# A change to a kernel

A Trainium2 kernel in raw Bass for eight cores. Each change is traced through the code before it is run; then its result is given, and at the end why.

## The inputs

From the reference program:

~~~python
kernel_name = 'mk_prb_d1_jaxref_1024_64761f'
def setup_inputs(seed: int = 0):
    np.random.seed(seed)
    _w = jnp.asarray
    def _L0_attn_setup():
        import jax, jax.numpy as jnp
        import numpy as np
        key = jax.random.key(seed)
        ks = jax.random.split(key, 5)
        B, T, D = (4, 4096, 1024)
        x = jax.random.normal(ks[0], (B, T, D), dtype=jnp.float32)
        Wqkv = jax.random.normal(ks[1], (D, 3 * D), dtype=jnp.float32) * D ** (-0.5)
        bqkv = jax.random.normal(ks[2], (3 * D,), dtype=jnp.float32) * 0.02
        Wout = jax.random.normal(ks[3], (D, D), dtype=jnp.float32) * D ** (-0.5)
        bout = jax.random.normal(ks[4], (D,), dtype=jnp.float32) * 0.02
        return {'x': x, 'Wqkv': Wqkv, 'bqkv': bqkv, 'Wout': Wout, 'bout': bout}
    _L0_attn_in = _L0_attn_setup()
    def _L0_ffn_setup():
        import jax, jax.numpy as jnp
        import numpy as np
        D_IN, D_HID = (1024, 4096)
        def _ternary(key, shape):
            return jax.random.randint(key, shape, -1, 2).astype(jnp.float32)
        def _tlin(x, w, s):
            return jnp.einsum('bsi,oi->bso', x, w) * s
        key = jax.random.key(seed)
        ks = jax.random.split(key, 12)
        inv = lambda fan: 1.0 / np.sqrt(fan).astype(np.float32)
        return {'x': jax.random.normal(ks[0], (4, 2048, D_IN), dtype=jnp.float32), 'w1_w': _ternary(ks[1], (D_HID, D_IN)), 'w1_s': jax.random.uniform(ks[2], (D_HID,), dtype=jnp.float32) * inv(D_IN), 'w2_w': _ternary(ks[3], (D_HID, D_IN)), 'w2_s': jax.random.uniform(ks[4], (D_HID,), dtype=jnp.float32) * inv(D_IN), 'h1_w': _ternary(ks[5], (D_HID, D_HID)), 'h1_s': jax.random.uniform(ks[6], (D_HID,), dtype=jnp.float32) * inv(D_HID), 'h2_w': _ternary(ks[7], (D_HID, D_HID)), 'h2_s': jax.random.uniform(ks[8], (D_HID,), dtype=jnp.float32) * inv(D_HID), 'w3_w': _ternary(ks[9], (D_IN, D_HID)), 'w3_s': jax.random.uniform(ks[10], (D_IN,), dtype=jnp.float32) * inv(D_HID)}
    _L0_ffn_in = _L0_ffn_setup()
    _d = {
        "L0_attn_x": _L0_attn_in["x"],
        "L0_attn_Wqkv": _L0_attn_in["Wqkv"],
        "L0_attn_bqkv": _L0_attn_in["bqkv"],
        "L0_attn_Wout": _L0_attn_in["Wout"],
        "L0_attn_bout": _L0_attn_in["bout"],
        "L0_ffn_w1_w": _L0_ffn_in["w1_w"],
        "L0_ffn_w1_s": _L0_ffn_in["w1_s"],
        "L0_ffn_w2_w": _L0_ffn_in["w2_w"],
        "L0_ffn_w2_s": _L0_ffn_in["w2_s"],
        "L0_ffn_h1_w": _L0_ffn_in["h1_w"],
        "L0_ffn_h1_s": _L0_ffn_in["h1_s"],
        "L0_ffn_h2_w": _L0_ffn_in["h2_w"],
        "L0_ffn_h2_s": _L0_ffn_in["h2_s"],
        "L0_ffn_w3_w": _L0_ffn_in["w3_w"],
        "L0_ffn_w3_s": _L0_ffn_in["w3_s"],
    }
    _x0 = _d["L0_attn_x"]
    _d["L0_attn_x"] = jax.random.normal(jax.random.fold_in(jax.random.key(seed), 1), (4, 4096, 1024), dtype=_x0.dtype)
    del _x0
    return _d
~~~

## The kernel

This version passes the check below. Parts that the changes do not touch are left out, as marked.

~~~python
import numpy as np
import ml_dtypes
import concourse.bass as bass
import concourse.mybir as mybir
from concourse.bass_utils import run_bass_kernel_spmd
from contextlib import ExitStack
F32 = mybir.dt.float32
BF16 = mybir.dt.bfloat16
F16 = mybir.dt.float16
AF = mybir.ActivationFunctionType
ALU = mybir.AluOpType
B, T, D, H = 4, 4096, 1024, 4096
NCORES = 8
TT = 1024
DC = D // 128
HC = H // 128
# ... lines 17 to 22 stand in the diff
OPERAND = [
    {1: 0, 2: 2, 3: 5, 4: 6, 5: 1, 6: 3, 7: 4},
    {1: 7, 2: 9, 3: 10, 4: 3, 5: 8, 6: 0, 7: 1},
# ... lines 26 to 29 left out
NR = 9
class Ring:
# ... lines 32 to 34 left out
    def add(self, key):
        self.at[key] = len(self.items)
        self.items.append(key)
def ring_order():
    ring = Ring()
    for i in range(4):
        for kind in ("k", "q", "v"):
# ... lines 42 to 44 left out
    for t in range(2):
        for u in range(16):
            ring.add(("w1", t, u))
            ring.add(("w2", t, u))
            if t == 0 and u >= WO_FROM:
                ring.add(("wo",) + divmod(u - WO_FROM, 4))
        for g in range(NG):
            for part in ("S1", "A11", "A21", "A22", "A12"):
                ring.add((part, t, g))
# ... lines 54 to 88 stand in the diff
    x_hbm = nc.dram_tensor("x_fm", [D, T], F32, kind="ExternalInput").ap()
    wqkv = nc.dram_tensor("wqkv_t", [12, 128, 2048], F32, kind="ExternalInput").ap()
    wout = nc.dram_tensor("wout_t", [4, 128, 2048], F32, kind="ExternalInput").ap()
    w1 = nc.dram_tensor("w1_t", [16, 128, 2048], F32, kind="ExternalInput").ap()
    w2 = nc.dram_tensor("w2_t", [16, 128, 2048], F32, kind="ExternalInput").ap()
# ... lines 94 to 96 left out
    consts = nc.dram_tensor("consts", [128, 168], F32, kind="ExternalInput").ap()
    ones_h = nc.dram_tensor("ones_bf", [128, 128], BF16, kind="ExternalInput").ap()
# ... lines 99 to 101 left out
    RING = ring_order()
    PLACE, BEFORE = psum_order()
    with ExitStack() as ctx:
        en = ctx.enter_context
        cst = en(nc.sbuf_tensor("cst", [128, 168], F32))
        ones_sb = en(nc.sbuf_tensor("ones_sb", [128, 128], BF16))
        kv_acc = en(nc.sbuf_tensor("kv_acc", [128, 8], F32))
        kvp = en(nc.sbuf_tensor("kvp", [128, 8], F32))
        blk = en(nc.sbuf_tensor("blk", [128, 11 * 8192], F16))
        ring = en(nc.sbuf_tensor("ring", [128, NR * 2048], F16))
        ta = en(nc.sbuf_tensor("ta", [128, 512], F32))
        tb = en(nc.sbuf_tensor("tb", [128, 512], F32))
        tu = en(nc.sbuf_tensor("tu", [128, 512], F32))
        ps = en(nc.psum_tensor("ps", [128, 4096], F32))
        BK, BV, BO, S1C, S2C, H1C, H2C, S3C = 8, 16, 24, 32, 64, 96, 128, 160
        def block(b, lo=0, n=8192):
            return blk[:, b * 8192 + lo:b * 8192 + lo + n]
        def chunk(b, c, n=1):
            return block(b, c * 512, n * 512)
        def f32_at(b, lo, n):
            return block(b, lo // 2, 2 * n).bitcast(F32)
# ... lines 123 to 128 stand in the diff
        rstd_b = f32_at(5, 8192, TT)
        rq_b = f32_at(5, 12288, TT)
        rstdn_b = f32_at(6, 0, TT)
        prod = f32_at(6, 4096, TT)
        qbuf = [block(7), block(8)]
        xn_buf = [block(9), block(10)]
        xo = [f32_at(10, j * 4096, TT) for j in range(4)]
        sil = [ta[:, :].bitcast(F16), tb[:, :].bitcast(F16)]
        pt = [f32_at(1, j * 2048, 512) for j in range(8)]
        ot = [f32_at(3, j * 2048, 512) for j in range(8)]
        quads = blk[:, :].rearrange("p (b c t) -> p b c t", b=11, c=16)
        def rows(buf, c, n=TT):
# ... lines 141 to 156 stand in the diff
        s_save = sem("s_save")
# ... lines 158 to 186 stand in the diff
            t, g = divmod(G, NG)
            layer = 0 if g < 16 else 1 if g < 32 else 2
            return t, layer, g - LAYER_BASE[layer]
# ... lines 190 to 196 left out
            return t * 12 + layer * 4 + q + 1
        def taken(key):
            kind, i, n = key
# ... lines 200 to 210 stand in the diff
                return s_var, i + 1
            if kind == "w1":
                return s_sil, i * HC + n + 1
            if kind == "w2":
                return s_A, i * HC + n + 1
            return s_add, n + 1
# ... lines 217 to 223 stand in the diff
                return s_mm[kind], i * HC + 2 * n + 2
            if kind == "wo":
                return s_wo, i * DC + 2 * n + 2
# ... lines 227 to 230 left out
        count = [0] * NR
        for pos, (kind, _, _) in enumerate(RING.items):
# ... lines 233 to 235 left out
        def landed(eng, key):
            pos = RING.at[key]
            eng.wait_ge(s_w[pos % NR], fills[pos])
            return slot(pos)
        def weight_source(kind, i, n):
            if kind in ("k", "q", "v"):
                return wqkv[{"q": 0, "k": 4, "v": 8}[kind] + n, :, :]
            if kind in ("w1", "w2", "wo"):
                return {"w1": w1, "w2": w2, "wo": wout}[kind][n, :, :]
            quarter = ("A11", "A21", "A22", "A12").index(kind)
            layer, j = where(n)[1:]
            return (h1, h2, w3)[layer][j * 4 + quarter, :, :]
        def pool_program(po):
# ... lines 249 to 254 stand in the diff
                        po.wait_ge(s_S[2], ring_done(pos - NR)[1])
                po.dma_start(out=slot(pos), in_=weight_source(kind, i, n)).then_inc(s_w[pos % NR], 16)
        def out_rows(j, q):
            return j + (4 if q in (21, 22) else 0)
        Y = [(t, j, q) for t in range(2) for j in range(4) for q in (11, 22, 21, 12)]
        Y_AT = {key: n for n, key in enumerate(Y)}
        def y_place(t, j, q):
# ... lines 262 to 279 stand in the diff
                    sp.wait_ge(s_po[n % 4], 16 * (n // 4))
                sp.dma_start(out=xo[n % 4], in_=x_hbm[c * 128:(c + 1) * 128, t * TT:(t + 1) * TT]
# ... lines 282 to 284 left out
            for n in range(2 * DC):
                t, c = divmod(n, DC)
                sp.wait_ge(s_add, n + 1)
# ... lines 288 to 291 left out
            for j in range(4):
                sp.wait_ge(s_po[j], 64)
            def load_part(n):
                t, j, q = Y[n]
                r, col = y_place(t, j, q)
                sp.dma_start(out=pt[n % 8], in_=part_h[r, col]).then_inc(s_pt[n % 8], 16)
            for t in range(2):
                sp.wait_ge(s_P[7], group_of(t, 1, 15) + 1)
                if t == 0:
                    sp.wait_ge(s_P[2], group_of(0, 1, 15) + 1)
                    sp.dma_start(out=xn_buf[0], in_=xn1_h).then_inc(s_load, 16)
                for n in range(16 * t, 16 * t + 8):
                    load_part(n)
                for n in range(16 * t, 16 * t + 16):
                    _, j, q = Y[n]
                    r, col = y_place(t, j, q)
                    sp.wait_ge(s_y[q], t * 4 + j + 1)
                    sp.dma_start(out=out_h[r, col], in_=ot[n % 8]).then_inc(s_ot[n % 8], 16)
                    if n + 8 < 16 * t + 16:
                        load_part(n + 8)
            for j in range(8):
# ... lines 313 to 323 stand in the diff
                    pe.wait_ge(s_y[11], y_count(last))
# ... lines 325 to 373 stand in the diff
                    pe.wait_ge(s_load, 16)
                for u in range(16):
                    a = landed(pe, ("w1", t, u))
                    b = landed(pe, ("w2", t, u))
# ... lines 378 to 388 stand in the diff
                    if t == 0 and u >= WO_FROM:
                        attention_out(*divmod(u - WO_FROM, 4))
            def attention_out(s, u):
# ... lines 392 to 404 stand in the diff
            def product(k, G, w, first):
                t, layer, j = where(G)
                for kc in range(16):
                    if j == 0 and k in (1, 2, 3):
                        quad = {1: 11, 2: 21, 3: 22}[k]
                        if layer > 0:
                            pe.wait_ge(s_g[quad], t * 32 + LAYER_BASE[layer - 1] + kc + 1)
                        else:
                            pe.wait_ge(s_A, t * HC + 2 * kc + (1 if k == 1 else 2))
                    if j == 0 and k >= 4 and kc % 4 == 0:
                        pe.wait_ge(s_T[{4: 4, 5: 1, 6: 2, 7: 3}[k]], t_count(t, layer, kc // 4))
# ... lines 416 to 419 left out
            def finish(G):
                t, _, g = G // NG, 0, G % NG
# ... lines 422 to 426 left out
            def group(G):
# ... lines 428 to 450 left out
                product(2, G, landed(pe, ("A12", t, g)), False)
                pe.wait_ge(s_b, G + 1)
                pe.wait_ge(s_S[3], G + 1)
# ... lines 454 to 502 stand in the diff
                if t == 1:
                    ac.wait_ge(s_y[21], 4)
                    ac.wait_ge(s_y[12], 4)
                for n in range(HC):
                    v = t * HC + n
# ... lines 508 to 514 stand in the diff
                if layer == 2:
                    return
                n = j if q in (11, 12) else j + 16
                col = (H1C, H2C)[layer] + n
                ac.wait_ge(*after)
                if G == 0 and q == 22:
                    for r in range(4):
                        ac.wait_ge(s_po[r], 64)
                ac.activation(chunk(RESULT[layer][q], j), src, AF.Gelu,
                              scale=cst[:, col:col + 1]).then_inc(s_g[q], 1)
# ... lines 525 to 527 left out
            def group(G):
# ... lines 529 to 532 left out
                ac.wait_ge(s_P[1], G + 1)
                if g > 0:
                    if where(G - 1)[1] < 2:
                        ac.wait_ge(s_g[21], result_count(G - 1))
                    else:
                        ac.wait_ge(s_y[21], y_count(G - 1))
                else:
                    ac.wait_ge(s_A, (t + 1) * HC)
                ac.activation(ta[:, :], bank(1, G), AF.Identity).then_inc(s_a, 1)
# ... lines 542 to 598 stand in the diff
                ve.wait_ge(s_tp, j + 1)
                ve.scalar_tensor_tensor(prod, prod, 1.0, rstdn_b, ALU.mult, ALU.mult,
                                        accum_out=kvp[:, oc:oc + 1]).then_inc(s_tm, 1)
                ve.wait_ge(s_tm, j + 1)
                ve.tensor_add(kv_acc[:, oc:oc + 1], kv_acc[:, oc:oc + 1], kvp[:, oc:oc + 1]).then_inc(s_kv, 1)
            def scale_by_norm(s):
                ve.wait_ge(s_rq, s + 1)
                for oc in range(DC):
                    ve.tensor_mul(rows(qbuf[s], oc), rows(qbuf[s], oc), rq_b).then_inc(s_qs, 1)
            def scale_by_kv():
                ve.wait_ge(s_kv, 4 * DC)
                ve.wait_ge(s_qs, 2 * DC)
                for s in range(2):
                    for oc in range(DC):
                        ve.tensor_scalar(rows(qbuf[s], oc), rows(qbuf[s], oc), kv_acc[:, oc:oc + 1], None,
                                         ALU.mult).then_inc(s_qk, 1)
            def t_sum(n, t, layer, q):
                o = OPERAND[layer]
                count = t_count(t, layer, q)
                if n == 1:
                    out, a, b = o[5], o[5], o[1]
                elif n == 2:
                    ve.wait_ge(s_T[1], count)
                    out, a, b = o[6], o[3], o[5]
                elif n == 3:
                    ve.wait_ge(s_T[2], count)
                    out, a, b = o[7], o[6], o[1]
                else:
                    ve.wait_ge(s_T[2], count)
                    out, a, b = o[4], o[2], o[6]
                ve.tensor_tensor(chunk(out, 4 * q, 4), chunk(a, 4 * q, 4), chunk(b, 4 * q, 4),
                                 ALU.subtract).then_inc(s_T[n], 1)
            def gate(t):
# ... lines 632 to 644 stand in the diff
                    if t == 0 and upper and j < 8:
                        key_value(3, j)
# ... lines 647 to 658 left out
            def attention_out(first):
                for n in range(first, first + 2):
# ... lines 661 to 667 stand in the diff
                if layer < 2:
                    return
                n = Y_AT[(t, j, q)]
                col = S3C + out_rows(j, q)
                ve.wait_ge(*after)
# ... lines 673 to 675 left out
                ve.scalar_tensor_tensor(ot[n % 8], sum_ap, cst[:, col:col + 1], pt[n % 8],
                                        ALU.mult, ALU.add).then_inc(s_y[q], 1)
            def rest_22(G):
# ... lines 679 to 685 left out
                ve.tensor_tensor(tu[:, :], bank(7, G), ta[:, :], ALU.add).then_inc(s_u3, 1)
                ve.wait_ge(s_u3, G + 1)
                ve.tensor_tensor(tu[:, :], bank(5, G), tu[:, :], ALU.add).then_inc(s_c22, 1)
                output(G, 22, tu[:, :], (s_c22, G + 1))
            def rest_21_12(G):
                ve.wait_ge(s_P[4], G + 1)
                ve.tensor_tensor(ta[:, :], bank(4, G), ta[:, :], ALU.add).then_inc(s_c21, 1)
                output(G, 21, ta[:, :], (s_c21, G + 1))
                ve.wait_ge(s_P[3], G + 1)
                ve.tensor_tensor(tb[:, :], bank(3, G), tb[:, :], ALU.add).then_inc(s_c12, 1)
                output(G, 12, tb[:, :], (s_c12, G + 1))
            def group(G):
# ... lines 698 to 706 left out
                ve.tensor_tensor(s1, a21, a22, ALU.add).then_inc(s_S[1], 1)
# ... lines 708 to 712 left out
                ve.tensor_tensor(a11, s1, a11, ALU.subtract).then_inc(s_S[2], 1)
# ... lines 714 to 734 left out
                ve.tensor_tensor(tb[:, :], bank(6, G), ta[:, :], ALU.add).then_inc(s_b, 1)
# ... lines 736 to 743 left out
                ve.tensor_tensor(a12, a12, a11, ALU.subtract).then_inc(s_S[4], 1)
# ... lines 745 to 752 left out
                if g == NG - 1:
                    rest_22(G)
# ... lines 755 to 770 stand in the diff
                    group(t * NG + g)
        with nc.Block() as body:
# ... lines 773 to 778 left out
def _prep_shared(inp):
# ... lines 780 to 783 left out
    def halves(w):
        return w.reshape(2, 16, 128, -1).transpose(1, 0, 2, 3).reshape(w.shape)
# ... lines 786 to 801 left out
    consts = np.zeros((128, 168), np.float32)
# ... lines 803 to 834 left out
~~~

## The check

Each version is built for the chip and then run in the instruction-level simulator with its race detector on. The run must end, and the outputs must be finite and agree with the reference within bounds. A version can fail by a data race, a semaphore race, a deadlock, NaN or inf, wrong values, a read of memory that it has not written, or a refusal by the build. The simulator fills memory that was never written with NaN and refuses most reads of bytes that still belong to an earlier tile.

## Change 1, to the kernel above

~~~diff
--- before.py
+++ after.py
@@ -17,6 +17,9 @@
 EPS = 1e-5
 f32 = np.float32
 TILES = [2, 3, 0, 1]
+PIECES = [(0, 0, 512), (0, 512, 512), (1, 0, 1024), (2, 0, 1024), (3, 0, 1024)]
+QP = (3, 4)
+NORMS = [("k", 0), ("k", 1), ("k", 2), ("k", 3), ("q", 3), ("k", 4), ("q", 4)]
 LAYER_GROUPS = [16, 16, 4]
 LAYER_BASE = [0, 16, 32]
 NG = 36
@@ -54,35 +57,52 @@
     return ring
 def psum_order():
     place, before, last = {}, {}, {}
-    def use(key, p):
-        place[key] = p
-        before[key] = last.get(p)
-        last[p] = key
-    use(("sum", 0, 0), "B")
-    use(("ssq", 0, 0), "C")
-    for i in range(4):
+    def use(key, *banks):
+        place[key] = banks
+        before[key] = []
+        for b in banks:
+            if last.get(b) is not None and last[b] not in before[key]:
+                before[key].append(last[b])
+            last[b] = key
+    def pair(n):
+        return 2 * n, 2 * n + 1
+    def stats(p):
+        half = (p,) if p < 2 else (0, 1)
+        use(("sum", p, 0), *[2 + h for h in half])
+        use(("ssq", p, 0), *[4 + h for h in half])
+    stats(0)
+    for p, (_, lo, n) in enumerate(PIECES):
+        half = (p,) if p < 2 else (0, 1)
+        if p < 4 and p > 0:
+            stats(p + 1)
         for oc in range(DC):
-            use(("k", i, oc), "DC"[oc % 2])
-        use(("kn", i, 0), "A")
-        if i < 3:
-            use(("sum", i + 1, 0), "B")
-            use(("ssq", i + 1, 0), "C")
-        if i >= 2:
-            for oc in range(DC):
-                use(("q", i, oc), "DBC"[oc % 3])
-            use(("qn", i, 0), "A")
+            if p < 2:
+                use(("k", p, oc), (6, 7, 0, 1)[oc % 4])
+            else:
+                use(("k", p, oc), *pair((3, 0)[oc % 2]))
+            if p == 0 and oc == 3:
+                stats(1)
+        use(("kn", p, 0), *[4 + h for h in half])
         for oc in range(DC):
-            use(("v", i, oc), "DBCA"[oc % 4])
+            if p in QP:
+                use(("q", p, oc), *pair((3, 0, 1)[oc % 3]))
+        if p in QP:
+            use(("qn", p, 0), 2, 3)
+        for oc in range(DC):
+            if p < 2:
+                use(("v", p, oc), (6, 7, 0, 1)[oc % 4])
+            else:
+                use(("v", p, oc), *pair((3, 0, 2 if p in QP else 1)[oc % 3]))
     for t in range(2):
         for n in range(HC):
-            use(("w1", t, n), "BCDA"[(2 * n) % 4])
-            use(("w2", t, n), "BCDA"[(2 * n + 1) % 4])
+            use(("w1", t, n), *pair((1, 2, 3, 0)[(2 * n) % 4]))
+            use(("w2", t, n), *pair((1, 2, 3, 0)[(2 * n + 1) % 4]))
             if t == 0 and n % 2 and n // 2 >= WO_FROM:
                 m = n - 1 - 2 * WO_FROM
-                use(("wo", 0, m), "BCDA"[m % 4])
-                use(("wo", 0, m + 1), "BCDA"[(m + 1) % 4])
-        use(("st", t, 0), "A")
-        use(("st", t, 1), "B")
+                use(("wo", 0, m), *pair((1, 2, 3, 0)[m % 4]))
+                use(("wo", 0, m + 1), *pair((1, 2, 3, 0)[(m + 1) % 4]))
+        use(("st", t, 0), 0, 1)
+        use(("st", t, 1), 2, 3)
     return place, before
 def build_program():
     nc = bass.Bass("TRN2", target_bir_lowering=False, dynamic_dma_scratch_size=4096)
@@ -123,6 +143,10 @@
         xs = [blk[:, j * 2048:(j + 1) * 2048].bitcast(F32) for j in range(10)]
         xb = [block(2, 4096 + j * 1024, 1024).bitcast(BF16) for j in range(2)]
         sq = [block(2, 6144 + j * 1024, 1024).bitcast(BF16) for j in range(2)]
+        sq_odd = [block(6, 4096 + j * 1024, 1024).bitcast(BF16) for j in range(2)]
+        kp = [block(6, 6144 + j * 1024, 1024).bitcast(BF16) for j in range(2)]
+        kp += [ta[:, :].bitcast(BF16), tb[:, :].bitcast(BF16)]
+        kp_odd = tu[:, :].bitcast(BF16)
         kbuf, vbuf = block(3), block(4)
         tmp_f = f32_at(5, 0, TT)
         u_b = f32_at(5, 4096, TT)
@@ -141,16 +165,24 @@
             return buf[:, c * n:(c + 1) * n]
         def slot(pos, n=2048):
             return ring[:, (pos % NR) * 2048:(pos % NR) * 2048 + n]
-        def wide(p, h=None):
-            base = "ABCD".index(p) * 1024
-            return ps[:, base:base + 1024] if h is None else ps[:, base + h * 512:base + (h + 1) * 512]
+        def area(key):
+            banks = PLACE[key]
+            return ps[:, banks[0] * 512:(banks[-1] + 1) * 512]
+        def halves(key):
+            return [ps[:, b * 512:(b + 1) * 512] for b in PLACE[key]]
+        def seg(ap, p):
+            _, lo, n = PIECES[p]
+            return ap[:, lo:lo + n]
+        def steps(ap, p):
+            _, lo, n = PIECES[p]
+            return [ap[:, c:c + 512] for c in range(lo, lo + n, 512)]
         def bank(k, G):
             n = {1: 0, 2: 0, 6: 1, 7: 1, 4: 1}.get(k, 2 + G % 2)
             return ps[:, n * 512:(n + 1) * 512]
         def sem(name):
             return en(nc.semaphore(name))
-        s_ini = sem("s_ini")
-        s_x = [sem(f"s_x{j}") for j in range(10)]
+        s_ini, s_one = sem("s_ini"), sem("s_one")
+        s_x = [sem(f"s_x{j}") for j in range(14)]
         s_w = [sem(f"s_w{j}") for j in range(NR)]
         s_xo = [sem(f"s_xo{j}") for j in range(4)]
         s_po = [sem(f"s_po{j}") for j in range(4)]
@@ -158,29 +190,40 @@
         s_load = sem("s_load")
         s_pt = [sem(f"s_pt{j}") for j in range(8)]
         s_ot = [sem(f"s_ot{j}") for j in range(8)]
-        s_sum, s_nrm, s_wo = sem("s_sum"), sem("s_nrm"), sem("s_wo")
+        s_sum, s_ssq, s_nrm, s_wo = sem("s_sum"), sem("s_ssq"), sem("s_nrm"), sem("s_wo")
         s_mm = {kind: sem("s_mm_" + kind) for kind in ("k", "q", "v", "w1", "w2")}
         s_P = {k: sem(f"s_P{k}") for k in range(1, 8)}
         s_take = {kind: sem("s_take_" + kind) for kind in ("k", "q", "v")}
-        s_sq, s_u2, s_ln, s_rstd = sem("s_sq"), sem("s_u2"), sem("s_ln"), sem("s_rstd")
+        s_sqx, s_sqk = sem("s_sqx"), sem("s_sqk")
+        s_u2, s_ln, s_rstd = sem("s_u2"), sem("s_ln"), sem("s_rstd")
         s_kln, s_rk, s_qln, s_rq = sem("s_kln"), sem("s_rk"), sem("s_qln"), sem("s_rq")
         s_sil, s_a = sem("s_sil"), sem("s_a")
         s_g = {q: sem(f"s_g{q}") for q in (11, 12, 21, 22)}
         s_set, s_xb, s_mean, s_var, s_ub = sem("s_set"), sem("s_xb"), sem("s_mean"), sem("s_var"), sem("s_ub")
+        s_sqp, s_kp = sem("s_sqp"), sem("s_kp")
         s_na, s_xn, s_tp, s_tm, s_kv = sem("s_na"), sem("s_xn"), sem("s_tp"), sem("s_tm"), sem("s_kv")
         s_qs, s_qk, s_A, s_add = sem("s_qs"), sem("s_qk"), sem("s_A"), sem("s_add")
         s_S = {n: sem(f"s_S{n}") for n in range(1, 5)}
         s_T = {n: sem(f"s_T{n}") for n in range(1, 5)}
         s_b, s_u3, s_c22, s_c21, s_c12 = sem("s_b"), sem("s_u3"), sem("s_c22"), sem("s_c21"), sem("s_c12")
         s_y = {q: sem(f"s_y{q}") for q in (11, 12, 21, 22)}
-        SQ = {}
-        for c in range(DC):
-            SQ[("x", 0, c)] = len(SQ)
-        for i in range(4):
-            for kind, j in (("k", i), ("x", i + 1), ("q", i)):
-                if (kind == "x" and j < 4) or (kind == "q" and i >= 2) or kind == "k":
-                    for c in range(DC):
-                        SQ[(kind, j, c)] = len(SQ)
+        X_FILL = {}
+        count = [0] * 10
+        for p in range(5):
+            for c in range(DC):
+                if p < 2:
+                    X_FILL[(p, c)] = (c - c % 2 if p else 10 + c // 2), 16
+                    count[c] = 16 * (c % 2 == 0)
+                else:
+                    j = ((p - 1) * DC + c) % 10
+                    count[j] += 16
+                    X_FILL[(p, c)] = j, count[j]
+        def x_slot(p, c):
+            return xs[(PIECES[p][0] * DC + c) % 10]
+        def x_landed(eng, p, c):
+            j, value = X_FILL[(p, c)]
+            eng.wait_ge(s_x[j], value)
+            return seg(x_slot(p, c), p)
         def group_of(t, layer, j):
             return t * NG + LAYER_BASE[layer] + j
         def where(G):
@@ -200,11 +243,11 @@
             if kind in ("k", "v"):
                 return s_take[kind], i * DC + n + 1
             if kind == "q":
-                return s_take["q"], (i - 2) * DC + n + 1
+                return s_take["q"], (i - 3) * DC + n + 1
             if kind == "kn":
                 return s_kln, i + 1
             if kind == "qn":
-                return s_qln, i - 1
+                return s_qln, i - 2
             if kind == "sum":
                 return s_mean, i + 1
             if kind == "ssq":
@@ -217,7 +260,7 @@
         def ring_done(pos):
             kind, i, n = RING.items[pos]
             if kind in ("k", "v"):
-                return s_mm[kind], i * DC + 2 * n + 2
+                return s_mm[kind], (i + 1) * DC + 2 * n + 2
             if kind == "q":
                 return s_mm["q"], (i - 2) * DC + 2 * n + 2
             if kind in ("w1", "w2"):
@@ -249,6 +292,10 @@
             for pos, (kind, i, n) in enumerate(RING.items):
                 if kind == "S1":
                     continue
+                if pos == 0:
+                    po.wait_ge(s_x[11], 16)
+                if pos == 2:
+                    po.wait_ge(s_x[4], 16)
                 if pos >= NR:
                     po.wait_ge(*ring_done(pos - NR))
                     if RING.items[pos - NR][0] == "S1":
@@ -262,18 +309,29 @@
             r, col = out_rows(j, q), t * TT + (512 if q in (12, 22) else 0)
             return slice(r * 128, (r + 1) * 128), slice(col, col + 512)
         def sp_program(sp):
-            sp.dma_start(out=cst[:, :], in_=consts).then_inc(s_ini, 16)
-            sp.dma_start(out=ones_sb[:, :], in_=ones_h).then_inc(s_ini, 16)
-            for n in range(4 * DC):
-                i, c = divmod(n, DC)
-                if n >= 10:
-                    sp.wait_ge(s_xn, n - 9)
-                sp.dma_start(out=xs[n % 10], in_=x_hbm[c * 128:(c + 1) * 128, TILES[i] * TT:(TILES[i] + 1) * TT]
-                             ).then_inc(s_x[n % 10], 16)
-            sp.wait_ge(s_xn, 4 * DC)
+            sp.dma_start(out=ones_sb[:, :], in_=ones_h).then_inc(s_one, 16)
+            for p in range(2):
+                if p == 1:
+                    sp.dma_start(out=cst[:, :], in_=consts).then_inc(s_ini, 16)
+                    sp.wait_ge(s_x[12], 16)
+                t0 = TILES[0] * TT + p * 512
+                for c in range(0, DC, 2):
+                    sp.dma_start(out=blk[:, c * 2048:(c + 2) * 2048].bitcast(F32).rearrange("p (c t) -> p c t", c=2)
+                                 [:, :, p * 512:(p + 1) * 512],
+                                 in_=x_hbm[c * 128:(c + 2) * 128, t0:t0 + 512].rearrange("(c p) t -> p c t", c=2)
+                                 ).then_inc(s_x[X_FILL[(p, c)][0]], 16)
+            for p in range(2, 5):
+                i = PIECES[p][0]
+                for c in range(DC):
+                    n = i * DC + c
+                    if n >= 10:
+                        sp.wait_ge(s_xn, n - 9 + DC)
+                    sp.dma_start(out=xs[n % 10], in_=x_hbm[c * 128:(c + 1) * 128, TILES[i] * TT:(TILES[i] + 1) * TT]
+                                 ).then_inc(s_x[n % 10], 16)
+            sp.wait_ge(s_xn, 5 * DC)
             sp.dma_start(out=xn1_h, in_=xn_buf[1]).then_inc(s_save, 16)
             sp.wait_ge(s_save, 16)
-            sp.wait_ge(s_mm["v"], 4 * DC)
+            sp.wait_ge(s_mm["v"], 5 * DC)
             def load_x(n):
                 t, c = divmod(n, DC)
                 if n >= 4:
@@ -313,11 +371,11 @@
                 sp.wait_ge(s_ot[j], 64)
         def pe_program(pe):
             def room(key):
-                if BEFORE[key] is not None:
-                    if BEFORE[key][0] == "st":
-                        products_taken(BEFORE[key])
+                for old in BEFORE[key]:
+                    if old[0] == "st":
+                        products_taken(old)
                     else:
-                        pe.wait_ge(*taken(BEFORE[key]))
+                        pe.wait_ge(*taken(old))
             def products_taken(key):
                 last = group_of(key[1], 2, 3)
                 if key[2] == 0:
@@ -325,49 +383,51 @@
                     pe.wait_ge(s_c21, last + 1)
                 else:
                     pe.wait_ge(s_c12, last + 1)
-            def norm_mm(p, key, first, last):
-                n = SQ[key]
-                pe.wait_ge(s_sq, n + 1)
-                for h in range(2):
-                    m = pe.matmul(wide(p, h), ones_sb[:, :], sq[n % 2][:, h * 512:(h + 1) * 512],
-                                  start=first, stop=last)
+            def stat_pair(p, j):
+                J = p * 4 + j
+                if j == 0:
+                    room(("sum", p, 0))
+                    room(("ssq", p, 0))
+                pe.wait_ge(s_xb, J + 1)
+                for out, src in zip(halves(("sum", p, 0)), steps(xb[J % 2], p)):
+                    m = pe.matmul(out, ones_sb[:, :], src, start=(j == 0), stop=(j == 3))
+                m.then_inc(s_sum, 1)
+                pe.wait_ge(s_sqp, J + 1)
+                for out, src in zip(halves(("ssq", p, 0)), steps(sq[J % 2], p)):
+                    m = pe.matmul(out, ones_sb[:, :], src, start=(j == 0), stop=(j == 3))
+                m.then_inc(s_ssq, 1)
+            def norm_pair(kind, p, j):
+                key = (kind + "n", p, 0)
+                if j == 0:
+                    room(key)
+                J = NORMS.index((kind, p)) * 4 + j
+                pe.wait_ge(s_kp, J + 1)
+                for out, src in zip(halves(key), steps(kp[j], p)):
+                    m = pe.matmul(out, ones_sb[:, :], src, start=(j == 0), stop=(j == 3))
                 m.then_inc(s_nrm, 1)
-            def stats(i):
-                room(("sum", i, 0))
-                room(("ssq", i, 0))
-                for c in range(DC + 2):
-                    if c >= 2:
-                        norm_mm("C", ("x", i, c - 2), c == 2, c == DC + 1)
-                    if c < DC:
-                        k = i * DC + c
-                        pe.wait_ge(s_xb, k + 1)
-                        for h in range(2):
-                            m = pe.matmul(wide("B", h), ones_sb[:, :], xb[k % 2][:, h * 512:(h + 1) * 512],
-                                          start=(c == 0), stop=(c == DC - 1))
-                        m.then_inc(s_sum, 1)
-            def proj(kind, i, normed):
-                xn = xn_buf[i % 2]
-                if normed:
-                    room((kind + "n", i, 0))
-                for u in range(4):
-                    w = landed(pe, (kind, i, u))
-                    for jo in range(2):
-                        oc = 2 * u + jo
-                        p = PLACE[(kind, i, oc)]
-                        room((kind, i, oc))
-                        for kc in range(DC):
-                            if oc == 0 and kind == "k":
-                                pe.wait_ge(s_xn, i * DC + kc + 1)
-                            for h in range(2):
-                                m = pe.matmul(wide(p, h), w[:, kc * 256 + jo * 128:kc * 256 + (jo + 1) * 128],
-                                              rows(xn, kc)[:, h * 512:(h + 1) * 512],
-                                              start=(kc == 0), stop=(kc == DC - 1))
-                        m.then_inc(s_mm[kind], 1)
-                        if normed and oc >= 2:
-                            norm_mm("A", (kind, i, oc - 2), oc == 2, False)
-                if normed:
-                    norm_mm("A", (kind, i, DC - 2), False, False)
-                    norm_mm("A", (kind, i, DC - 1), False, True)
+            def out_tile(kind, p, oc):
+                i = PIECES[p][0]
+                w = landed(pe, (kind, i, oc // 2))
+                room((kind, p, oc))
+                for kc in range(DC):
+                    if oc == 0 and kind == "k":
+                        pe.wait_ge(s_xn, p * DC + kc + 1)
+                    lo = kc * 256 + oc % 2 * 128
+                    for out, src in zip(halves((kind, p, oc)), steps(rows(xn_buf[i % 2], kc), p)):
+                        m = pe.matmul(out, w[:, lo:lo + 128], src, start=(kc == 0), stop=(kc == DC - 1))
+                m.then_inc(s_mm[kind], 1)
+            def first_tiles():
+                for oc in range(4):
+                    room(("k", 0, oc))
+                w = [landed(pe, ("k", 0, oc // 2)) for oc in range(4)]
+                for kc in range(DC):
+                    pe.wait_ge(s_xn, kc + 1)
+                    for oc in range(4):
+                        lo = kc * 256 + oc % 2 * 128
+                        m = pe.matmul(halves(("k", 0, oc))[0], w[oc][:, lo:lo + 128],
+                                      steps(rows(xn_buf[0], kc), 0)[0], start=(kc == 0), stop=(kc == DC - 1))
+                        if kc == DC - 1:
+                            m.then_inc(s_mm["k"], 1)
             def hidden1(t):
                 xn = xn_buf[0]
                 if t == 1:
@@ -378,11 +438,11 @@
                     for jo in range(2):
                         n = 2 * u + jo
                         for kind, w in (("w1", a), ("w2", b)):
-                            p = PLACE[(kind, t, n)]
+                            p = halves((kind, t, n))
                             room((kind, t, n))
                             for kc in range(DC):
                                 for h in range(2):
-                                    m = pe.matmul(wide(p, h), w[:, kc * 256 + jo * 128:kc * 256 + (jo + 1) * 128],
+                                    m = pe.matmul(p[h], w[:, kc * 256 + jo * 128:kc * 256 + (jo + 1) * 128],
                                                   rows(xn, kc)[:, h * 512:(h + 1) * 512],
                                                   start=(kc == 0), stop=(kc == DC - 1))
                             m.then_inc(s_mm[kind], 1)
@@ -392,13 +452,13 @@
                 w = landed(pe, ("wo", s, u))
                 for jo in range(2):
                     n = s * DC + 2 * u + jo
-                    p = PLACE[("wo", 0, n)]
+                    p = halves(("wo", 0, n))
                     room(("wo", 0, n))
                     for kc in range(DC):
                         if u == 0 and jo == 0:
                             pe.wait_ge(s_qk, s * DC + kc + 1)
                         for h in range(2):
-                            m = pe.matmul(wide(p, h), w[:, kc * 256 + jo * 128:kc * 256 + (jo + 1) * 128],
+                            m = pe.matmul(p[h], w[:, kc * 256 + jo * 128:kc * 256 + (jo + 1) * 128],
                                           rows(qbuf[s], kc)[:, h * 512:(h + 1) * 512],
                                           start=(kc == 0), stop=(kc == DC - 1))
                     m.then_inc(s_wo, 1)
@@ -454,49 +514,85 @@
                 product(7, G, slot(RING.at[("A21", t, g)]), False)
                 if g == NG - 1:
                     finish(G)
-            pe.wait_ge(s_ini, 32)
-            stats(0)
-            for i in range(4):
-                proj("k", i, True)
-                if i < 3:
-                    stats(i + 1)
-                if i >= 2:
-                    proj("q", i, True)
-                proj("v", i, False)
+            pe.wait_ge(s_one, 16)
+            for j in range(4):
+                stat_pair(0, j)
+            first_tiles()
+            stat_pair(1, 0)
+            stat_pair(1, 1)
+            for oc in range(4, DC):
+                out_tile("k", 0, oc)
+                if oc < 6:
+                    stat_pair(1, oc - 2)
+            for oc in range(DC):
+                out_tile("v", 0, oc)
+                if oc >= 4:
+                    norm_pair("k", 0, oc - 4)
+            for p in range(1, 5):
+                for oc in range(DC):
+                    out_tile("k", p, oc)
+                    if p < 4 and oc % 2:
+                        stat_pair(p + 1, oc // 2)
+                normed = "k"
+                if p in QP:
+                    for oc in range(DC):
+                        out_tile("q", p, oc)
+                        if oc < 4:
+                            norm_pair("k", p, oc)
+                    normed = "q"
+                for oc in range(DC):
+                    out_tile("v", p, oc)
+                    if oc < 4:
+                        norm_pair(normed, p, oc)
             for t in range(2):
                 hidden1(t)
                 for g in range(NG):
                     group(t * NG + g)
         def act_program(ac):
-            def square(key, src_ap, after):
-                n = SQ[key]
-                ac.wait_ge(*after)
-                if n >= 2:
-                    ac.wait_ge(s_nrm, n - 1)
-                ac.activation(sq[n % 2], src_ap, AF.Square).then_inc(s_sq, 1)
-            def stats(i):
-                for c in range(DC):
-                    k = i * DC + c
-                    square(("x", i, c), xb[k % 2], (s_xb, k + 1))
-                ac.wait_ge(s_mean, i + 1)
-                ac.activation(u_b, tmp_f, AF.Square).then_inc(s_u2, 1)
-                ac.wait_ge(s_var, i + 1)
-                ac.activation(rstd_b, rstd_b, AF.Ln, bias=f32(EPS)).then_inc(s_ln, 1)
-                ac.wait_ge(s_ln, i + 1)
-                ac.activation(rstd_b, rstd_b, AF.Exp, scale=f32(-0.5)).then_inc(s_rstd, 1)
-            def take(kind, i, dst, bias0):
-                for oc in range(DC):
-                    value = (i - 2 if kind == "q" else i) * DC + oc + 1
-                    if kind in ("k", "v") and i > 0:
-                        ac.wait_ge(s_tp, (i - 1) * DC + oc + 1)
-                    ac.wait_ge(s_mm[kind], value)
-                    ac.activation(rows(dst, oc), wide(PLACE[(kind, i, oc)]), AF.Identity,
-                                  bias=cst[:, bias0 + oc:bias0 + oc + 1]).then_inc(s_take[kind], 1)
-                    if kind != "v":
-                        square((kind, i, oc), rows(dst, oc), (s_take[kind], value))
-            def inverse_norm(key, dst, s_mid, s_out, value):
-                ac.wait_ge(s_nrm, SQ[key] + 1)
-                ac.activation(dst, wide("A"), AF.Ln).then_inc(s_mid, 1)
+            def square_x(p, c):
+                J = p * 4 + c // 2
+                src = x_landed(ac, p, c)
+                if c % 2 == 0 and J >= 2:
+                    ac.wait_ge(s_ssq, J - 1)
+                out = sq_odd[J % 2] if c % 2 else sq[J % 2]
+                ac.activation(seg(out, p), src, AF.Square).then_inc(s_sqx, 1)
+            def rstd(p):
+                mean, r, u = seg(tmp_f, p), seg(rstd_b, p), seg(u_b, p)
+                ac.wait_ge(s_mean, p + 1)
+                ac.activation(u, mean, AF.Square).then_inc(s_u2, 1)
+                ac.wait_ge(s_var, p + 1)
+                ac.activation(r, r, AF.Ln, bias=f32(EPS)).then_inc(s_ln, 1)
+                ac.wait_ge(s_ln, p + 1)
+                ac.activation(r, r, AF.Exp, scale=f32(-0.5)).then_inc(s_rstd, 1)
+            def take(kind, p, oc):
+                i = PIECES[p][0]
+                dst, bias0, value = {"k": (kbuf, BK, p * DC + oc + 1), "v": (vbuf, BV, p * DC + oc + 1),
+                                     "q": (qbuf[i - 2], 0, (p - 3) * DC + oc + 1)}[kind]
+                dst = seg(rows(dst, oc), p)
+                if kind != "q" and i > 0:
+                    ac.wait_ge(s_tp, (i - 1) * DC + oc + 1)
+                ac.wait_ge(s_mm[kind], value)
+                ac.activation(dst, area((kind, p, oc)), AF.Identity,
+                              bias=cst[:, bias0 + oc:bias0 + oc + 1]).then_inc(s_take[kind], 1)
+                if kind == "v":
+                    return
+                n, j = NORMS.index((kind, p)), oc // 2
+                if oc % 2 == 0 and n > 0:
+                    ac.wait_ge(s_nrm, n * 4 + j - 3)
+                if oc % 2 and n * 4 + j > 0:
+                    ac.wait_ge(s_kp, n * 4 + j)
+                ac.wait_ge(s_take[kind], value)
+                ac.activation(seg(kp_odd if oc % 2 else kp[j], p), dst, AF.Square).then_inc(s_sqk, 1)
+            def inverse_norm(kind, p):
+                dst, s_mid, s_out, value = {"k": (rstdn_b, s_kln, s_rk, p + 1),
+                                            "q": (rq_b, s_qln, s_rq, p - 2)}[kind]
+                dst = seg(dst, p)
+                if kind == "k" and p > 1:
+                    ac.wait_ge(s_kv, PIECES[p][0] * DC)
+                if kind == "q" and p > 3:
+                    ac.wait_ge(s_qs, DC)
+                ac.wait_ge(s_nrm, NORMS.index((kind, p)) * 4 + 4)
+                ac.activation(dst, area((kind + "n", p, 0)), AF.Ln).then_inc(s_mid, 1)
                 ac.wait_ge(s_mid, value)
                 ac.activation(dst, dst, AF.Exp, scale=f32(-0.5)).then_inc(s_out, 1)
             def gate(t):
@@ -508,7 +604,7 @@
                     ac.wait_ge(s_mm["w1"], v + 1)
                     if n > 1:
                         ac.wait_ge(s_A, v - 1)
-                    ac.activation(sil[n % 2], wide(PLACE[("w1", t, n)]), AF.Silu,
+                    ac.activation(sil[n % 2], area(("w1", t, n)), AF.Silu,
                                   scale=cst[:, S1C + n:S1C + n + 1]).then_inc(s_sil, 1)
             def results(G, q, src, after):
                 t, layer, j = where(G)
@@ -542,57 +638,84 @@
                 if g > 0:
                     results(G - 1, 12, tb[:, :], (s_c12, G))
                 results(G, 11, bank(1, G), (s_P[2], G + 1))
-            ac.wait_ge(s_ini, 32)
-            stats(0)
-            for i in range(4):
-                take("k", i, kbuf, BK)
-                if i > 0:
-                    ac.wait_ge(s_kv, i * DC)
-                inverse_norm(("k", i, DC - 1), rstdn_b, s_kln, s_rk, i + 1)
-                if i < 3:
-                    stats(i + 1)
-                if i >= 2:
-                    take("q", i, qbuf[i - 2], 0)
-                    if i == 3:
-                        ac.wait_ge(s_qs, DC)
-                    inverse_norm(("q", i, DC - 1), rq_b, s_qln, s_rq, i - 1)
-                take("v", i, vbuf, BV)
+            for c in range(DC):
+                square_x(0, c)
+            rstd(0)
+            for c in range(DC):
+                square_x(1, c)
+            ac.wait_ge(s_ini, 16)
+            for oc in range(DC):
+                if oc == 4:
+                    rstd(1)
+                take("k", 0, oc)
+            for oc in range(DC):
+                take("v", 0, oc)
+            inverse_norm("k", 0)
+            for p in range(1, 5):
+                for oc in range(DC):
+                    take("k", p, oc)
+                    if p < 4:
+                        square_x(p + 1, oc)
+                if p < 4:
+                    rstd(p + 1)
+                normed = "k"
+                if p in QP:
+                    for oc in range(DC):
+                        take("q", p, oc)
+                        if oc == 4:
+                            inverse_norm("k", p)
+                    normed = "q"
+                for oc in range(DC):
+                    take("v", p, oc)
+                    if oc == 4:
+                        inverse_norm(normed, p)
             for t in range(2):
                 gate(t)
                 for g in range(NG):
                     group(t * NG + g)
         def dve_program(ve):
-            def stats(i):
-                for c in range(DC):
-                    k = i * DC + c
-                    ve.wait_ge(s_x[k % 10], 16 * (k // 10 + 1))
-                    if k >= 2:
-                        ve.wait_ge(s_sum, k - 1)
-                        ve.wait_ge(s_sq, SQ[("x",) + divmod(k - 2, DC)] + 1)
-                    ve.tensor_copy(xb[k % 2], xs[k % 10]).then_inc(s_xb, 1)
-                ve.wait_ge(s_nrm, SQ[("x", i, DC - 1)] + 1)
-                if i:
-                    ve.wait_ge(s_xn, i * DC)
-                ve.tensor_scalar(tmp_f, wide("B"), float(1.0 / D), None, ALU.mult).then_inc(s_mean, 1)
-                ve.wait_ge(s_u2, i + 1)
-                ve.scalar_tensor_tensor(rstd_b, wide("C"), float(1.0 / D), u_b,
+            def stat_pair(p, j):
+                J = p * 4 + j
+                a = x_landed(ve, p, 2 * j)
+                b = x_landed(ve, p, 2 * j + 1)
+                if J >= 2:
+                    ve.wait_ge(s_sum, J - 1)
+                ve.tensor_tensor(seg(xb[J % 2], p), a, b, ALU.add).then_inc(s_xb, 1)
+                ve.wait_ge(s_sqx, p * DC + 2 * j + 2)
+                ve.tensor_tensor(seg(sq[J % 2], p), seg(sq[J % 2], p), seg(sq_odd[J % 2], p),
+                                 ALU.add).then_inc(s_sqp, 1)
+            def norm_pair(kind, p, j):
+                n = NORMS.index((kind, p))
+                ve.wait_ge(s_sqk, n * DC + 2 * j + 2)
+                ve.tensor_tensor(seg(kp[j], p), seg(kp[j], p), seg(kp_odd, p), ALU.add).then_inc(s_kp, 1)
+            def rstd(p):
+                mean, r, u = seg(tmp_f, p), seg(rstd_b, p), seg(u_b, p)
+                ve.wait_ge(s_sum, p * 4 + 4)
+                if p:
+                    ve.wait_ge(s_xn, p * DC)
+                ve.tensor_scalar(mean, area(("sum", p, 0)), float(1.0 / D), None, ALU.mult).then_inc(s_mean, 1)
+                ve.wait_ge(s_ssq, p * 4 + 4)
+                ve.wait_ge(s_u2, p + 1)
+                ve.scalar_tensor_tensor(r, area(("ssq", p, 0)), float(1.0 / D), u,
                                         ALU.mult, ALU.subtract).then_inc(s_var, 1)
-                ve.wait_ge(s_rstd, i + 1)
-                ve.tensor_mul(u_b, tmp_f, rstd_b).then_inc(s_ub, 1)
-                ve.wait_ge(s_ub, i + 1)
-                if i >= 2:
-                    ve.wait_ge(s_mm["v"], (i - 1) * DC)
-                for c in range(DC):
-                    k = i * DC + c
-                    ve.tensor_mul(xs[k % 10], xs[k % 10], rstd_b).then_inc(s_na, 1)
-                    ve.wait_ge(s_na, k + 1)
-                    ve.tensor_tensor(rows(xn_buf[i % 2], c), xs[k % 10], u_b, ALU.subtract).then_inc(s_xn, 1)
+                ve.wait_ge(s_rstd, p + 1)
+                ve.tensor_mul(u, mean, r).then_inc(s_ub, 1)
+                ve.wait_ge(s_ub, p + 1)
+                if p >= 3:
+                    ve.wait_ge(s_mm["v"], (p - 1) * DC)
+            def normalise(p, c):
+                k = p * DC + c
+                a = seg(x_slot(p, c), p)
+                ve.tensor_mul(a, a, seg(rstd_b, p)).then_inc(s_na, 1)
+                ve.wait_ge(s_na, k + 1)
+                ve.tensor_tensor(seg(rows(xn_buf[PIECES[p][0] % 2], c), p), a, seg(u_b, p),
+                                 ALU.subtract).then_inc(s_xn, 1)
             def key_value(i, oc):
                 j = i * DC + oc
                 if oc == 0:
-                    ve.wait_ge(s_rk, i + 1)
-                ve.wait_ge(s_take["k"], j + 1)
-                ve.wait_ge(s_take["v"], j + 1)
+                    ve.wait_ge(s_rk, i + 2)
+                ve.wait_ge(s_take["k"], j + 1 + DC)
+                ve.wait_ge(s_take["v"], j + 1 + DC)
                 if j:
                     ve.wait_ge(s_tm, j)
                 ve.tensor_mul(prod, rows(kbuf, oc), rows(vbuf, oc)).then_inc(s_tp, 1)
@@ -632,13 +755,12 @@
                 for n in range(HC):
                     v = t * HC + n
                     j, upper = divmod(n, 2)
-                    p = PLACE[("w2", t, n)]
                     ve.wait_ge(s_mm["w2"], v + 1)
                     ve.wait_ge(s_sil, v + 1)
                     o = OPERAND[0]
                     two = (o[2], o[3]) if upper else (o[1], o[5])
                     ve.scalar_tensor_tensor(quads[:, two[0]:two[1] + 1:two[1] - two[0], j, :],
-                                            wide(p).rearrange("p (h t) -> p h t", h=2),
+                                            area(("w2", t, n)).rearrange("p (h t) -> p h t", h=2),
                                             cst[:, S2C + n:S2C + n + 1],
                                             sil[n % 2].rearrange("p (h t) -> p h t", h=2),
                                             ALU.mult, ALU.mult).then_inc(s_A, 1)
@@ -661,7 +783,7 @@
                     ve.wait_ge(s_wo, n + 1)
                     ve.wait_ge(s_xo[n % 4], 16 * (n // 4 + 1))
                     c = n % DC
-                    ve.scalar_tensor_tensor(xo[n % 4], wide(PLACE[("wo", 0, n)]), cst[:, BO + c:BO + c + 1],
+                    ve.scalar_tensor_tensor(xo[n % 4], area(("wo", 0, n)), cst[:, BO + c:BO + c + 1],
                                             xo[n % 4], ALU.add, ALU.add).then_inc(s_add, 1)
             def output(G, q, sum_ap, after):
                 t, layer, j = where(G)
@@ -755,16 +877,36 @@
                     rest_21_12(G)
             ve.memset(kv_acc[:, :], 0.0).then_inc(s_set, 1)
             ve.wait_ge(s_set, 1)
-            ve.wait_ge(s_ini, 32)
-            stats(0)
-            for i in range(4):
-                if i < 3:
-                    stats(i + 1)
-                if i >= 2:
-                    scale_by_norm(i - 2)
-                if i < 3:
-                    for oc in range(DC):
-                        key_value(i, oc)
+            for j in range(4):
+                stat_pair(0, j)
+            rstd(0)
+            for c in range(DC):
+                normalise(0, c)
+                if c % 2:
+                    stat_pair(1, c // 2)
+            rstd(1)
+            for c in range(DC):
+                normalise(1, c)
+                if c % 2:
+                    norm_pair("k", 0, c // 2)
+            for p in range(1, 5):
+                for oc in range(DC):
+                    if p > 1:
+                        key_value(p - 2, oc)
+                    if oc % 2:
+                        if p < 4:
+                            stat_pair(p + 1, oc // 2)
+                        norm_pair("k", p, oc // 2)
+                if p < 4:
+                    rstd(p + 1)
+                for c in range(DC):
+                    if p < 4:
+                        normalise(p + 1, c)
+                    if p in QP and c % 2:
+                        norm_pair("q", p, c // 2)
+                if p in QP:
+                    scale_by_norm(p - 3)
+            ve.wait_ge(s_ini, 16)
             for t in range(2):
                 gate(t)
                 for g in range(NG):
~~~

### Trace

1. Hunks in order.
 - Constants: `PIECES` splits tile 0 into two 512-column pieces. `QP` and `NORMS` are added.
 - `psum_order`: places become tuples of banks 0..7, and `before` becomes a list.
 - Buffers: `sq_odd` and `kp` go in block 6, `kp[2:]` in `ta` and `tb`, `kp_odd` in `tu`.
 - Helpers and semaphores: `area`, `halves`, `seg`, `steps`; `s_one`, `s_ssq`, `s_sqx`, `s_sqk`, `s_sqp`, `s_kp`; `s_x` grows to 14; `X_FILL` replaces `SQ`.
 - `taken` and `ring_done` get new offsets, and Pool waits on `s_x[11]` and `s_x[4]`.
 - SP: half-tile loads of chunk pairs, then full tiles.
 - PE: `stat_pair`, `norm_pair`, `out_tile`, `first_tiles` and a new main order. `hidden1` and `attention_out` only rename places.
 - ACT: `square_x`, `rstd`, `take`, `inverse_norm` and a new order.
 - DVE: pair sums, `rstd(p)`, `normalise`, shifted `key_value` counts and a new order.

2. Do the new buffers overlap? `f32_at(6, 0, TT)` takes elements 0..2047 of block 6, and `prod` takes 2048..4095. `sq_odd` takes 4096..6143 and `kp[0:2]` takes 6144..8191. `xs[9]` ends at element 20480, where `xb[0]` starts. `ta`, `tb` and `tu` hold 1024 bf16 each. All are disjoint, and the first writer of each is an ACT or DVE instruction that precedes its read.

3. `X_FILL`. Piece 0 uses `s_x[10..13]` at 16. Piece 1 uses `s_x[0,2,4,6]` at 16. Piece 2 has n=8..15: slots 8 and 9 at 16, slot 0 at 32, slot 1 at 16, and so on. The SP increments agree. The reuse wait is `s_xn, n - 9 + DC`. At n=10 this is 9, meaning piece 1 chunk 0 is normalised, which follows both halves' reads. At n=31 it is 30, piece 3 chunk 5, which is item 21 in slot 1. That matches.

4. Can Pool's wait for `s_x[4]` at 16 be met by the increments of n=14? That load waits for `s_xn` 13, hence `rstd(1)`, hence PE's `stat_pair(1, 3)`. PE runs that after `out_tile("k", 0, 5)`, which needed ring position 2, issued after Pool's wait. It is ordered.

5. PSUM banks. `stats(0)` takes 2 and 4, `stats(1)` takes 3 and 5. k(0,·) rotates 6,7,0,1. kn0 takes bank 4 after ssq0. `stats(2)` is placed before k(1,0) but issued after k(1,1); those share no bank. kn1 in bank 5 follows ssq2 through `s_var` 3. In piece 2, v at oc=2 takes banks 2,3 after sum3. q3 takes 2,3 after sum4, and v3 takes 4,5 after kn3. Each `room` names the prior user, and one accumulation group lives in a bank at a time.

6. Square buffers. For J>=2 an even square waits `s_ssq` J-1, so PE has read `sq[J%2]`. PE's read required `s_sqp`, so DVE has also read the matching `sq_odd`. `xb` waits `s_sum` J-1. These counts hold.

7. `kp` counts. An even take waits `s_nrm, n * 4 + j - 3`, which is the previous norm's read of `kp[j]`. An odd take waits `s_kp, n * 4 + j`, which is DVE's read of `kp_odd` for the previous pair. The values are right for memory safety. Can they be reached in the engines' orders?

8. ACT by hand at the start: `square_x(0, 0..7)`, `rstd(0)`, `square_x(1, 0..7)`, the wait on `s_ini`, then the loop `if oc == 4: rstd(1)` followed by `take("k", 0, oc)`.
 - oc=0: n=0, j=0, no `s_nrm` wait; square into `kp[0]`, `s_sqk`=1.
 - oc=1: j=0, so `n * 4 + j > 0` is false; square into `kp_odd`, `s_sqk`=2.
 - oc=2: square into `kp[1]`, `s_sqk`=3.
 - oc=3: j=1, so `if oc % 2 and n * 4 + j > 0` holds and ACT executes `ac.wait_ge(s_kp, 1)`. `rstd(1)` is not yet issued; it comes at oc=4.

9. Who raises `s_kp`? Only DVE's `norm_pair`. Its first call is in the loop after `rstd(1)`: `normalise(1, c)`, then `if c % 2: norm_pair("k", 0, c // 2)`. DVE must therefore leave its own `rstd(1)` first.

10. DVE by hand: four `stat_pair(0, j)`, `rstd(0)`, eight `normalise(0, c)` with `stat_pair(1, 0..3)`, then `rstd(1)`. That waits `s_sum` 8 and `s_xn` 8, issues the mean so `s_mean`=2, waits `s_ssq` 8, then `ve.wait_ge(s_u2, p + 1)` with value 2. `s_u2` is raised only by ACT's `ac.activation(u, mean, AF.Square)` in `rstd`. ACT's `rstd(0)` gave 1. The second comes from ACT's `rstd(1)`, behind the oc=3 take.

11. Could another path let either engine through? PE reaches `stat_pair(1, 3)` after oc=5: k(0,4) and k(0,5) need `s_take["k"]` 1 and 2, which are given. So DVE does arrive at the `s_u2` wait. PE then does k(0,6) and k(0,7) on takes 3 and 4; take 4 is the oc=3 activation, issued before the `s_kp` wait. v(0,0) in bank 6 needs take 5, which never comes. PE stops too, and it raises neither `s_kp` nor `s_u2` anyway. The Trainium skill's architecture overview gives each engine its own instruction stream, joined only by semaphores; a semaphore wait holds everything behind it in ACT's stream.

12. The cycle is ACT at `s_kp` >= 1, needing DVE `norm_pair("k", 0, 0)`, which sits behind DVE `s_u2` >= 2, which needs ACT `rstd(1)`, which sits behind ACT `s_kp` >= 1. No timing alters it.

13. Remaining places. `key_value(0, oc)` waits `s_rk` 2 and takes `oc + 1 + DC`, so both halves are in. `ring_done` for k and v at i=0 gives `DC + 2n + 2`, the second piece's use. For i=1 the `key_value` counts match piece 2. At p=1 ACT's odd takes from oc=3 on wait for DVE's `norm_pair("k", 1, ·)`, interleaved with `stat_pair(2, ·)` with no `rstd` between, so that pattern is live. Only the piece 0 and 1 handover is crossed.

14. Ranking. No race was found in the accesses before the stop, and the operand shapes agree: one 512-column bank for pieces 0 and 1, two banks later. The certain event is the ACT/DVE cycle during tile 0's second half. The forecast is a deadlock, with ACT on `s_kp` and DVE on `s_u2`.

Verdict before the run: it deadlocks (chance of passing: 2 in 100).

### Result

The version deadlocked.

~~~text
DeadlockException: Deadlock detected!
simulate(): machine quiescent with 5 timeline(s) still parked — deadlock:
  Core 0: PE waits for DVE, DVE waits for PE.
  Core 0: PE is stuck at I-332 (EventSemaphore, just before kernel.py:427): s_xn (Sem193) is 6 and must be >= 7. DVE I-13978 (TensorTensor, kernel.py:711) would add 1, but comes 6 instructions after I-13972, where DVE is stuck; 33 more instructions would add to it.
  Core 0: DVE is stuck at I-13972 (EventSemaphore, just before kernel.py:683): s_sum (Sem151) is 4 and must be >= 5. PE I-343 (Matmult, kernel.py:393) would add 1, but comes 11 instructions after I-332, where PE is stuck; 15 more instructions would add to it.
  Core 0: PL is stuck at I-18579 (EventSemaphore, just before kernel.py:303): s_mm_k (Sem155) is 0 and must be >= 10. PE I-338 (Matmult, kernel.py:427) would add 1, but comes 6 instructions after I-332, where PE is stuck; 39 more instructions would add to it.
  Core 0: SP is stuck at I-59 (EventSemaphore, just before kernel.py:329): s_xn (Sem193) is 6 and must be >= 9. DVE I-13978 (TensorTensor, kernel.py:711) would add 1, but comes 6 instructions after I-13972, where DVE is stuck; 33 more instructions would add to it.
  Core 0: ACT is stuck at I-17115 (EventSemaphore, just before kernel.py:558): s_ssq (Sem152) is 4 and must be >= 5. PE I-345 (Matmult, kernel.py:397) would add 1, but comes 13 instructions after I-332, where PE is stuck; 15 more instructions would add to it.
~~~

## Trying a fix

PE, in `first_tiles`, waits for `s_xn` >= 7 and has 6. DVE has run `normalise(0, 0..5)` and, at c=5, enters the added `stat_pair(1, 2)`: J=6 asks `s_sum` >= 5. Piece 0 gave 4; the fifth comes from PE's `stat_pair(1, 0)`, placed after `first_tiles`. ACT's `s_ssq` >= 5, SP and Pool wait behind that ring. DVE must deliver all eight chunks before its third pair of piece 1; moving only pairs 2 and 3 leaves PE's tiles and both buffer guards intact. Trace steps 8 to 12 hold as a second, hidden cycle: ACT's take at oc=3 wants `s_kp` 1 before its `rstd(1)`, which DVE needs first. Running `rstd(1)` at oc=3 cures it, since PE's last statistics need only takes 1 and 2.

~~~diff
--- before.py
+++ after.py
@@ -646,5 +646,5 @@
             ac.wait_ge(s_ini, 16)
             for oc in range(DC):
-                if oc == 4:
+                if oc == 3:
                     rstd(1)
                 take("k", 0, oc)
@@ -883,6 +883,8 @@
             for c in range(DC):
                 normalise(0, c)
-                if c % 2:
+                if c in (1, 3):
                     stat_pair(1, c // 2)
+            for j in range(2, 4):
+                stat_pair(1, j)
             rstd(1)
             for c in range(DC):
~~~

DVE now reaches `s_xn` 8 using only `s_sum` 3 and 4, so PE leaves `first_tiles` and raises the fifth and sixth sums. ACT then finishes its squares and three takes; PE needs two for k(0,4) and k(0,5), so `rstd(1)` completes before `s_kp` is asked. Counts and buffers stay the same. Orders recounted for pieces 1 to 4 close. The remaining risk is a race or a left-out line that the deadlock hid. Chance of passing: 85 in 100.

The patched version passed the check.

The run confirms that both cycles are gone, with neither edit tested alone; the patched version was not run on a chip. It cures the fault and keeps every wait. DVE's third pair of piece 1 now stands behind chunks 6 and 7 instead of in front of them. "DVE must deliver all eight chunks" is too strong: PE issuing its first pairs inside `first_tiles` would also do. "Trace steps 8 to 12 hold" is false for claims in 8, 10 and 11.

## Why change 1 failed

The deciding rule is that a wait which guards the reuse of a buffer must not stand in front of work that the reading engine needs before it reaches that read. It comes from the code's waits. Before the change, one DVE `stats(i)` did a whole tile's statistics and then its normalisation, and PE ran `stats(i)` before `proj("k", i, True)`, so no later statistics stood inside a normalising loop.

The second cycle has the same form in ACT: with `kp_odd` a single buffer, the wait for its reuse stood in front of the `rstd(1)` that DVE needs before it can free it. Before the change ACT's key squares waited on PE's `s_nrm`, not on a DVE sum.

With separate instruction streams joined by semaphores, as the Trainium skill's architecture overview has it, a chip would hang too (not run).

The trace in hindsight. The forecast was right, but by a wrong cause: steps 8 to 12 decided it on a cycle the run does not reach.

Step 10 runs "eight `normalise(0, c)` with `stat_pair(1, 0..3)`" without the `s_sum` waits; DVE stops after six normalisations. Step 8 likewise lets ACT through `square_x(1, 0..7)`, although c=4 has a wait on `s_ssq` that is not met. Step 11's "DVE does arrive at the `s_u2` wait" and "PE then does k(0,6) and k(0,7)" are false, since PE stops in `first_tiles`. Its takes 1 and 2, "which are given", are not given either, since ACT stops in its squares. So is its "PE reaches `stat_pair(1, 3)` after oc=5", for the same reason. Step 14's "The certain event is the ACT/DVE cycle" is false, and its "ACT on `s_kp` and DVE on `s_u2`" should read `s_ssq` and `s_sum`.

The cycle of step 12 does stand in the failing code, behind the first, and would have stopped the kernel next (not run).

To carry over. When a change interleaves a later piece's work, guarded by buffer-reuse waits, into an earlier piece's loop on one engine, run that loop to each reuse wait whose count has still to be raised, and check that the engine raising the count can do so without work that stands behind the wait.
